# A change to a kernel

A Trainium2 kernel in raw Bass for eight cores. Each change is traced through the code before it is run; then its result is given, and at the end why.

## The inputs

From the reference program:

~~~python
kernel_name = 'mk_seq_preln_d1_jaxref_1024_e22fb6'
def setup_inputs(seed: int = 0):
    np.random.seed(seed)
    _w = jnp.asarray
    def _L0_attn_setup():
        import jax, jax.numpy as jnp
        import numpy as np
        import math
        D_MODEL, HEADS, KQ = (1024, 16, 64)
        B, S = (4, 2048)
        key = jax.random.key(seed)
        k0, k1, k2, k3, k4 = jax.random.split(key, 5)
        scale = D_MODEL ** (-0.5)
        return {'x_BSE': jax.random.normal(k0, (B, S, D_MODEL), dtype=jnp.float32), 'w_q': jax.random.normal(k1, (D_MODEL, HEADS, KQ), dtype=jnp.float32) * scale, 'w_k': jax.random.normal(k2, (D_MODEL, HEADS, KQ), dtype=jnp.float32) * scale, 'w_v': jax.random.normal(k3, (D_MODEL, HEADS, KQ), dtype=jnp.float32) * scale, 'w_o': jax.random.normal(k4, (D_MODEL, HEADS, KQ), dtype=jnp.float32) * scale}
    _L0_attn_in = _L0_attn_setup()
    def _L0_ffn_setup():
        import jax, jax.numpy as jnp
        import numpy as np
        N_HEADS = 4
        RAILS = 64
        RAIL_W = 16
        MULT = 4
        N_EMBD = RAILS * RAIL_W
        B, T = (4, 2048)
        key = jax.random.key(seed)
        k1, k2, k3, k4 = jax.random.split(key, 4)
        x = jax.random.normal(k1, (B, T, N_EMBD), dtype=jnp.float32)
        rail_maker = jax.random.normal(k2, (N_HEADS, RAILS, RAIL_W, RAIL_W), dtype=jnp.float32) * 0.02
        rail_up_proj = jax.random.normal(k3, (N_HEADS, RAILS, RAIL_W * MULT, RAIL_W), dtype=jnp.float32) * 0.02
        w_cproj = jax.random.normal(k4, (N_EMBD, N_EMBD * MULT * N_HEADS), dtype=jnp.float32) * 0.02
        return {'x': x, 'rail_maker': rail_maker, 'rail_up_proj': rail_up_proj, 'w_cproj': w_cproj}
    _L0_ffn_in = _L0_ffn_setup()
    _d = {
        "L0_attn_x_BSE": _L0_attn_in["x_BSE"],
        "L0_attn_w_q": _L0_attn_in["w_q"],
        "L0_attn_w_k": _L0_attn_in["w_k"],
        "L0_attn_w_v": _L0_attn_in["w_v"],
        "L0_attn_w_o": _L0_attn_in["w_o"],
        "L0_ffn_rail_maker": _L0_ffn_in["rail_maker"],
        "L0_ffn_rail_up_proj": _L0_ffn_in["rail_up_proj"],
        "L0_ffn_w_cproj": _L0_ffn_in["w_cproj"],
    }
    _x0 = _d["L0_attn_x_BSE"]
    _d["L0_attn_x_BSE"] = jax.random.normal(jax.random.fold_in(jax.random.key(seed), 1), (16, 2048, 1024), dtype=_x0.dtype)
    del _x0
    return _d
~~~

## The kernel

This version passes the check below. Parts that the changes do not touch are left out, as marked.

~~~python
import numpy as np
import ml_dtypes
import concourse.bass as bass
import concourse.mybir as mybir
from concourse.bass_utils import run_bass_kernel_spmd
F32 = mybir.dt.float32
BF16 = mybir.dt.bfloat16
AF = mybir.ActivationFunctionType
ALU = mybir.AluOpType
AX = mybir.AxisListType
S = 2048
E = 1024
NCH = 8
NPAIR = 8
MSHIFT = 60.0
STEPS = [(b, kt) for b in range(4) for kt in range(4 * b + 4)]
NST = len(STEPS)
NIT = NPAIR * NST
DIAG = [i for i, (b, kt) in enumerate(STEPS) if kt >= 4 * b]
BLOCK_END = {i: b for i, (b, kt) in enumerate(STEPS) if kt == 4 * b + 3}
NU = 64
SB = 16512
O_X = 0
O_R = (65536, 98304)
O_SL = (131072, 147456)
O_P = 163840
O_DN = 172032
O_W = 180224
O_STG = 188416
O_XC = 196608
O_MEAN = 204800
O_RS = 206848
O_CONST = 208896
UNIT_MM = {"K": 8, "Q": 8, "V": 32, "NK": 1, "NQ": 1, "BC": 2, "RL": 16, "M": 8, "E": 8, "O": 8}
UNIT_COST = {"K": 4, "Q": 4, "V": 1.3, "NK": 4, "NQ": 4, "BC": 1, "RL": 1, "M": 4, "E": 4, "O": 4}
def pair_units(s, p):
    names = ["K0", "Q0", "K1", "Q1", "NK0", "NQ0", "V0", "K2", "Q2", "NK1", "NQ1", "V1",
             "K3", "Q3", "NK2", "NQ2", "V2", "NK3", "NQ3", "V3"]
    return [(nm[:-1], s, p, int(nm[-1])) for nm in names] + [("BC", s, p, 0)]
def plan(s):
    if s == 0:
        before = []
        names = ["M0", "E0", "M1", "E1", "K0", "Q0", "V0", "M2", "E2", "K1", "Q1", "NK0", "NQ0", "V1",
                 "M3", "E3", "K2", "Q2", "NK1", "NQ1", "V2", "K3", "Q3", "NK2", "NQ2", "NK3", "NQ3", "V3"]
        for nm in names:
            before.append((nm[:-1], s, 0, int(nm[-1])))
        before.append(("BC", s, 0, 0))
    else:
        before = pair_units(s, 0)
    by_step = []
    for p in range(NPAIR - 1):
        us = pair_units(s, p + 1)
        if s == 0 and p == 0:
            us = us + [("RL", 0, 0, i) for i in range(8)]
        items = [(u, j) for u in us for j in range(UNIT_MM[u[0]])]
        total = sum(UNIT_COST[u[0]] for u, j in items)
        width = [512 - 128 * max(0, kt - 4 * b) for b, kt in STEPS]
        chunks = [[] for _ in STEPS]
        done, t, upto = 0.0, 0, width[0] / sum(width)
        for u, j in items:
            while done / total >= upto and t < NST - 1:
                t += 1
                upto += width[t] / sum(width)
            chunks[t].append((u, j))
            done += UNIT_COST[u[0]]
        by_step += chunks
    own = [[] for _ in STEPS]
    for i in range(64):
        own[12 + i * 12 // 64].append((("O", s, 0, i // 8), i % 8))
        own[24 + i * 8 // 64].append((("O", s, 1, i // 8), i % 8))
    for i in range(32):
        own[32 + i * 8 // 32].append((("O", s, 2, i // 8), i % 8))
    own[35] += [(("M", s, 1, 0), j) for j in range(8)]
    own[38] += [(("E", s, 1, 0), j) for j in range(8)]
    by_step += own
    behind = [("O", s, 2, ec) for ec in range(4, 8)] + [("O", s, 3, ec) for ec in range(4)]
    behind += [("M", s, 1, 1)] + [("O", s, 3, ec) for ec in range(4, 8)] + [("E", s, 1, 1)]
    return before, by_step, behind
PLAN = [plan(0), plan(1)]
UID = {}
# ... lines 81 to 83 left out
        UID[_u] = len(UID)
    for _c in _st:
        for _u, _j in _c:
            if _j == 0:
                UID[_u] = len(UID)
    for _u in _h:
        UID[_u] = len(UID)
NF = len(UID)
def ln_index(s, second, sp):
    return 4 * (2 * s + second) + sp
FF_NORMS = [
    {0: (0, 1, 2), 1: (0, 1, 3), 6: (1, 0, 0), 12: (1, 0, 1), 18: (1, 0, 2), 24: (1, 0, 3)},
    {0: (1, 1, 2), 1: (1, 1, 3)},
]
LN_ORDER = [(s, second, sp) for s in range(2) for second in range(2) for sp in range(4)]
LI = {}
for _s in range(2):
    for _k in sorted(FF_NORMS[_s]):
        LI[FF_NORMS[_s][_k]] = len(LI)
def build_program():
    nc = bass.Bass("TRN2", target_bir_lowering=False)
    xt = nc.dram_tensor("xt", [2, E, S], F32, kind="ExternalInput").ap()
    wqkv = nc.dram_tensor("wqkv", [NPAIR, 3, 128, 1024], F32, kind="ExternalInput").ap()
    wo = nc.dram_tensor("wo", [128, 8192], F32, kind="ExternalInput").ap()
    wcp = nc.dram_tensor("wcp", [16, 128, 8192], F32, kind="ExternalInput").ap()
    mkT = nc.dram_tensor("mkT", [128, 1024], F32, kind="ExternalInput").ap()
    upT = nc.dram_tensor("upT", [128, 4096], F32, kind="ExternalInput").ap()
    y = nc.dram_tensor("y", [2, E, S], F32, kind="ExternalOutput").ap()
    wcpb = nc.dram_tensor("wcpb", [16, 128, 8192], BF16, kind="Internal").ap()
    wob = nc.dram_tensor("wob", [128, 8192], BF16, kind="Internal").ap()
    railsd = nc.dram_tensor("railsd", [128, 4096], BF16, kind="Internal").ap()
# ... lines 115 to 128 left out
    def sb(name, shape, dt, off):
        return nc.alloc_sbuf_tensor_at(name, shape, dt, offset=SB + off)
    xbuf = sb("xbuf", [128, 16384], F32, O_X)
    lnt = [sb("ln1_0", [128, 16384], BF16, O_R[0]), sb("ln1_1", [128, 16384], BF16, O_R[1])]
    avt = [sb("avt_0", [128, 16384], BF16, O_R[1]), sb("avt_1", [128, 16384], BF16, O_R[0])]
    ln2 = [sb("ln2_0", [128, 16384], BF16, O_R[0]), sb("ln2_1", [128, 16384], BF16, O_R[1])]
    mkb = sb("mkb", [128, 1024], BF16, O_R[1] + 12288)
    upb = sb("upb", [128, 4096], BF16, O_R[1] + 14336)
    railt = sb("railt", [128, 4096], BF16, O_R[1] + 22528)
    qs = [sb("qs%d" % i, [128, 2048], BF16, O_SL[i]) for i in range(2)]
    ks = [sb("ks%d" % i, [128, 2048], BF16, O_SL[i] + 4096) for i in range(2)]
    vs = [sb("vs%d" % i, [128, 4096], BF16, O_SL[i] + 8192) for i in range(2)]
    wot = [sb("wot%d" % i, [128, 8192], BF16, O_SL[i]) for i in range(2)]
    wff = [sb("wff%d" % i, [128, 8192], BF16, O_SL[i]) for i in range(2)]
    pt = [sb("pt%d" % i, [128, 1024], BF16, O_P + 2048 * i) for i in range(4)]
    dt_ = [sb("dt%d" % i, [128, 512], F32, O_DN + 4096 * i) for i in range(2)]
    nt = [sb("nt%d" % i, [128, 512], F32, O_DN + 4096 * i + 2048) for i in range(2)]
    hT = [sb("hT0", [128, 4096], BF16, O_P), sb("hT1", [128, 4096], BF16, O_DN)]
    wk = sb("wk", [128, 1024], BF16, O_W)
    wq = sb("wq", [128, 1024], BF16, O_W + 2048)
    wv = sb("wv", [128, 1024], BF16, O_W + 4096)
    sq = [sb("sq%d" % i, [128, 512], BF16, O_W + 6144 + 1024 * i) for i in range(2)]
    rails = sb("rails", [128, 4096], BF16, O_W)
    stg = [sb("stg%d" % i, [128, 512], F32, O_STG + 2048 * i) for i in range(4)]
    xc = sb("xc", [128, 4096], BF16, O_XC)
    mean = sb("mean", [128, 512], F32, O_MEAN)
    rs = sb("rs", [128, 512], F32, O_RS)
    mask2 = sb("mask2", [128, 256], BF16, O_CONST)
    onesm = sb("onesm", [128, 128], BF16, O_CONST + 512)
    ind = sb("ind", [128, 2], BF16, O_CONST + 768)
    crow = sb("crow", [128, 4], F32, O_CONST + 800)
    bias = [sb("bias%d" % i, [128, 8], F32, O_CONST + 832 + 32 * i) for i in range(2)]
    nmx = sb("nmx", [2, 8], F32, O_CONST + 896)
    kmx = sb("kmx", [2, 1], F32, O_CONST + 928)
# ... lines 163 to 166 left out
    psS = nc.alloc_psum_tensor("psS", [128, 2048], F32)
    psA = nc.alloc_psum_tensor("psA", [128, 1024], F32)
    psF = nc.alloc_psum_tensor("psF", [128, 1024], F32)
    def fbank(uid):
        return psF[:, 512 * (uid % 2):512 * (uid % 2) + 512]
    def cbank(n):
        b = n % 3
        return psF[:, 0:512] if b == 2 else psA[:, 512 * b:512 * b + 512]
    lbank = psF[:, 512:1024]
    from contextlib import ExitStack
    stack = ExitStack()
    def sem(name):
        return stack.enter_context(nc.semaphore(name))
    consts_in = sem("consts_in")
    crow_set = sem("crow_set")
    ones_set = sem("ones_set")
    mkup_in = sem("mkup_in")
    rail_st = sem("rail_st")
    rail_ld = sem("rail_ld")
    wob_st = sem("wob_st")
    wo_in = sem("wo_in")
    wcp_st = [sem("wcp_st%d" % i) for i in range(4)]
    w_in = {"K": sem("wk_in"), "Q": sem("wq_in"), "V": sem("wv_in")}
    wff_in = [sem("wff_in0"), sem("wff_in1")]
    x_in = [sem("x_in%d" % i) for i in range(4)]
    st_in = [sem("st_in%d" % i) for i in range(4)]
    y_out = [sem("y_out%d" % i) for i in range(4)]
    f_mm = sem("f_mm")
    f_out = [sem("f_out0"), sem("f_out1")]
    sq_ev = sem("sq_ev")
    km_ev = sem("km_ev")
    pr_ev = sem("pr_ev")
    lpr_ev = sem("lpr_ev")
    bd_ev = sem("bd_ev")
# ... lines 201 to 208 left out
    ln_cast = sem("ln_cast")
    ln_sq = sem("ln_sq")
    l_mm = sem("l_mm")
    l_mean = sem("l_mean")
    l_var = sem("l_var")
    ln_log = sem("ln_log")
    ln_rs = sem("ln_rs")
    ln_sub = sem("ln_sub")
    ln_done = sem("ln_done")
    r_mm = sem("r_mm")
    gelu = sem("gelu")
    c_mm = sem("c_mm")
    c_add = sem("c_add")
    def slot(s, p):
        return (s + p) % 2
    def wff_of(s, g):
        return wff[(slot(s, 7) + g) % 2]
    def ends(chunk):
        return [u for u, j in chunk if j == UNIT_MM[u[0]] - 1]
    def ln_src(key, c):
        s, second, sp = key
        if s == 1 and not second:
            return stg[c % 4][:]
        return xbuf[:, c * 2048 + sp * 512:c * 2048 + sp * 512 + 512]
    def ln_dst(key, c):
        s, second, sp = key
        t = ln2[s] if second else lnt[s]
        return t[:, c * 2048 + sp * 512:c * 2048 + sp * 512 + 512]
    def diag_index(T):
        return (T // NST) * len(DIAG) + DIAG.index(T % NST)
    def width(it):
        b, kt = STEPS[it % NST]
        return 512 - 128 * max(0, kt - 4 * b)
    def block_index(s, it):
        if 0 <= it < NIT and it % NST in BLOCK_END:
            return (s * NPAIR + it // NST) * 4 + BLOCK_END[it % NST]
        return None
    def wait_unit_out(eng, u):
        eng.wait_ge(f_out[UID[u] % 2], UID[u] // 2 + 1)
    def wait_unit_mm(eng, u):
        eng.wait_ge(f_mm, UID[u] + 1)
    def wait_mean_mm(eng, key):
        if ("M",) + key in UID:
            wait_unit_mm(eng, ("M",) + key)
        else:
            eng.wait_ge(l_mm, 2 * LI[key] + 1)
    def wait_square_mm(eng, key):
        if ("E",) + key in UID:
            wait_unit_mm(eng, ("E",) + key)
        else:
            eng.wait_ge(l_mm, 2 * LI[key] + 2)
    def wait_var(eng, key):
        if ("E",) + key in UID:
            wait_unit_out(eng, ("E",) + key)
        else:
            eng.wait_ge(l_var, LI[key] + 1)
    def tensor(pe):
        def unit(u, j):
            kind, s, p, i = u
            uid = UID[u]
            ps = fbank(uid)
            n = s * NPAIR + p
            end = j == UNIT_MM[kind] - 1
            if j == 0:
                if uid >= 2:
                    pe.wait_ge(f_out[uid % 2], uid // 2)
                if kind in ("K", "Q", "V"):
                    if i == 0:
                        pe.wait_ge(w_in[kind], 16 * (n + 1))
                    if p == 0 and kind == "K":
                        pe.wait_ge(ln_done, 8 * ln_index(s, 0, i) + 8)
            if kind in ("K", "Q"):
                w = wk if kind == "K" else wq
                mm = pe.matmul(ps, w[:, 128 * j:128 * j + 128],
                               lnt[s][:, j * 2048 + i * 512:j * 2048 + i * 512 + 512],
                               start=(j == 0), stop=end)
            elif kind == "V":
                tt, c = divmod(j, 8)
                tok = c * 2048 + i * 512 + tt * 128
                mm = pe.matmul(ps[:, 128 * tt:128 * tt + 128], lnt[s][:, tok:tok + 128],
                               wv[:, 128 * c:128 * c + 128], start=(c == 0), stop=(c == 7))
            elif kind in ("NK", "NQ"):
                nn = n * 8 + 2 * i + (kind == "NQ")
                pe.wait_ge(sq_ev, nn + 1)
                mm = pe.matmul(ps[0:2, :], ind[:], sq[nn % 2][:], start=True, stop=True)
            elif kind == "BC":
                if j == 0:
                    pe.wait_ge(bd_ev, n + 1)
                mm = pe.matmul(ps[:, 4 * j:4 * j + 4], sel[:, 128 * j:128 * j + 128], bd[:, 0:4],
                               start=True, stop=True)
            elif kind == "RL":
                if i == 0 and j == 0:
                    pe.wait_ge(mkup_in, 32)
                g, t = divmod(j, 4)
                G = 4 * i + g
                mm = pe.matmul(ps[32 * t:32 * t + 32, 128 * g:128 * g + 128],
                               mkb[32 * t:32 * t + 32, 32 * G:32 * G + 32],
                               upb[32 * t:32 * t + 32, 128 * G:128 * G + 128],
                               start=True, stop=True, tile_position=(32 * t, 32 * t))
            elif kind == "O":
                if i == 0 and j == 0:
                    pe.wait_ge(wo_in, 16 * (s + 1))
                    pe.wait_ge(avt_ev, (s * NPAIR + 7) * 4 + p + 1)
                mm = pe.matmul(ps, wot[1 - slot(s, 7)][:, 1024 * j + 128 * i:1024 * j + 128 * i + 128],
                               avt[s][:, j * 2048 + p * 512:j * 2048 + p * 512 + 512],
                               start=(j == 0), stop=end)
            else:
                k = ln_index(s, p, i)
                if kind == "M":
                    pe.wait_ge(ln_cast, 8 * k + j + 1)
                else:
                    pe.wait_ge(ln_sq, 8 * k + j + 1)
                mm = pe.matmul(ps, onesm[:], xc[:, 512 * j:512 * j + 512], start=(j == 0), stop=end)
            if end:
                mm.then_inc(f_mm, 1)
        def scores(s, it):
            p, t = divmod(it, NST)
            b, kt = STEPS[t]
            T = s * NIT + it
# ... lines 328 to 336 left out
            for hh in range(2):
                mm = pe.matmul(
# ... lines 339 to 341 left out
                    start=True, stop=True)
            mm.then_inc(sc_mm, 1)
        def values(s, it):
            p, t = divmod(it, NST)
            b, kt = STEPS[t]
            T = s * NIT + it
# ... lines 348 to 368 left out
            if kt == 4 * b + 3:
                mm.then_inc(av_blk, 1)
        def rail(s, u, h):
            g, tt = divmod(u, 4)
            G = 2 * g + h
            c = G % 8
            qn = (s * NU + u) * 2 + h
            if qn > s * 2 * NU:
                pe.wait_ge(gelu, qn)
            else:
                pe.wait_ge(p_exp, (s + 1) * NIT)
                pe.wait_ge(rail_ld, 16 * (s + 1))
            if g < 4:
                pe.wait_ge(ln_done, 8 * ln_index(s, 1, tt) + c + 1)
            for t in range(4):
                mm = pe.matmul(psS[:, 512 * t:512 * t + 512],
                               rails[32 * t:32 * t + 32, 128 * G:128 * G + 128],
                               ln2[s][32 * t:32 * t + 32, c * 2048 + tt * 512:c * 2048 + tt * 512 + 512],
                               start=True, stop=True, tile_position=(32 * t, 0))
            mm.then_inc(r_mm, 1)
        def norm_sum(key, square):
            k = ln_index(*key)
            if square:
                pe.wait_ge(l_mean, LI[key] + 1)
            elif LI[key] > 0:
                pe.wait_ge(l_var, LI[key])
            for c in range(NCH):
                pe.wait_ge(ln_sq if square else ln_cast, 8 * k + c + 1)
                mm = pe.matmul(lbank, onesm[:], xc[:, 512 * c:512 * c + 512],
                               start=(c == 0), stop=(c == 7))
            mm.then_inc(l_mm, 1)
        pe.wait_ge(consts_in, 64)
        for s in range(2):
            before, by_step, behind = PLAN[s]
            if s == 1:
                pe.wait_ge(c_add, NU * NCH)
                pe.wait_ge(l_var, 6)
            for u in before:
                for j in range(UNIT_MM[u[0]]):
                    unit(u, j)
            for it in range(NIT + 2):
                if it < NIT:
                    scores(s, it)
                    for u, j in by_step[it]:
                        unit(u, j)
                if it >= 2:
                    values(s, it - 2)
            for u in behind:
                for j in range(UNIT_MM[u[0]]):
                    unit(u, j)
            rail(s, 0, 0)
            rail(s, 0, 1)
# ... lines 421 to 424 left out
            for u in range(NU):
                g, tt = divmod(u, 4)
                if tt == 0:
                    pe.wait_ge(wff_in[(slot(s, 7) + g) % 2], 16 * (8 * s + g // 2 + 1))
                for ec in range(NCH):
                    if ec == 2 and u - 1 in FF_NORMS[s]:
                        norm_sum(FF_NORMS[s][u - 1], True)
# ... lines 432 to 435 left out
                    if ec == 7 and u in FF_NORMS[s]:
                        norm_sum(FF_NORMS[s][u], False)
                    n = (s * NU + u) * NCH + ec
                    if n >= 3:
                        pe.wait_ge(c_add, n - 2)
                    for f in range(8):
                        if ec == 0 and f % 4 == 0:
                            pe.wait_ge(gelu, 2 * (s * NU + u) + 1 + f // 4)
                        mm = pe.matmul(cbank(n),
                                       wff_of(s, g)[:, 1024 * ec + 128 * f:1024 * ec + 128 * f + 128],
                                       hT[u % 2][:, 512 * f:512 * f + 512],
                                       start=(f == 0), stop=(f == 7))
                    mm.then_inc(c_mm, 1)
    def scalar(act):
        def cast(key, c):
            s, second, sp = key
            k = ln_index(*key)
            if c == 0:
                if k > 0:
                    wait_square_mm(act, LN_ORDER[k - 1])
                if second:
                    wait_unit_out(act, ("O", s, sp, 7))
                    wait_unit_out(act, ("O", s, sp, 6))
                elif s == 0:
                    act.wait_ge(x_in[sp], 32)
            if s == 1 and not second:
                m = 16 * sp + c
                act.wait_ge(st_in[m % 4], 16 * (m // 4 + 1))
            act.copy(xc[:, 512 * c:512 * c + 512], ln_src(key, c)).then_inc(ln_cast, 1)
        def mean_out(key, ps, out):
            k = ln_index(*key)
            wait_mean_mm(act, key)
            if k > 0:
                act.wait_ge(ln_done, 8 * k)
            act.copy(mean[:], ps)
            act.activation(rs[:], ps, AF.Square).then_inc(out, 1)
        def rstd(key):
            k = ln_index(*key)
            wait_var(act, key)
            act.activation(rs[:], rs[:], AF.Ln, bias=crow[:, 0:1]).then_inc(ln_log, 1)
            act.wait_ge(ln_log, k + 1)
            act.activation(rs[:], rs[:], AF.Exp, scale=-0.5).then_inc(ln_rs, 1)
        def unit(u):
            kind, s, p, i = u
            uid = UID[u]
            if kind == "K":
                wait_unit_mm(act, u)
                act.copy(ks[slot(s, p)][:, 512 * i:512 * i + 512], fbank(uid)).then_inc(f_out[uid % 2], 1)
            elif kind == "M":
                mean_out((s, p, i), fbank(uid), f_out[uid % 2])
        def bound(s, p):
            n = s * NPAIR + p
            act.wait_ge(pr_ev, n + 1)
            act.activation(lpr[:], pr[:], AF.Ln).then_inc(lpr_ev, 1)
            act.wait_ge(lpr_ev, n + 1)
            act.activation(bd[:], lpr[:], AF.Exp, scale=0.5).then_inc(bd_ev, 1)
        def exps(s, it):
            p, t = divmod(it, NST)
            b, kt = STEPS[t]
            T = s * NIT + it
# ... lines 496 to 500 left out
            for hh in range(2):
                ex = act.activation(
                    pt[T % 4][:, 512 * hh + 512 - w:512 * hh + 512],
                    psS[:, (T % 2) * 1024 + 512 * hh + 512 - w:(T % 2) * 1024 + 512 * hh + 512],
                    AF.Exp, bias=bias[n % 2][:, 4 * hh + b:4 * hh + b + 1], scale=0.125)
            ex.then_inc(p_exp, 1)
        def den_out(bi):
            act.wait_ge(av_blk, bi + 1)
            if bi >= 2:
                act.wait_ge(avt_ev, bi - 1)
            act.copy(dt_[bi % 2][0:64, :], psA[64:128, 0:512])
            act.copy(dt_[bi % 2][64:128, :], psA[0:64, 512:1024]).then_inc(d_cp, 1)
        def gelus(s, u, h):
            qn = (s * NU + u) * 2 + h
            act.wait_ge(r_mm, qn + 1)
            if u == 1 and h == 0:
                act.wait_ge(avt_ev, (s + 1) * NPAIR * 4)
            act.activation(hT[u % 2][:, 2048 * h:2048 * h + 2048], psS[:], AF.Gelu).then_inc(gelu, 1)
        act.wait_ge(crow_set, 1)
        for s in range(2):
            before, by_step, behind = PLAN[s]
            for u in before:
                if u[0] == "M":
                    for c in range(NCH):
                        cast((s, 0, u[3]), c)
                if u[0] == "BC":
                    bound(s, 0)
                unit(u)
                if u[0] == "E":
                    rstd((s, 0, u[3]))
            for it in range(NIT + 2):
                p, t = divmod(it, NST)
                if it < NIT:
                    exps(s, it)
                    if p == 7 and 26 <= t < 34:
                        cast((s, 1, 0), t - 26)
                    for u in ends(by_step[it]):
                        unit(u)
                    if p < 7 and (("V", s, p + 1, 3), 16) in by_step[it]:
                        bound(s, p + 1)
                    if p == 7 and t == 39:
                        rstd((s, 1, 0))
                bi = block_index(s, it - 2)
                if bi is not None:
                    den_out(bi)
            for c in range(NCH):
                cast((s, 1, 1), c)
            for u in behind:
                unit(u)
            rstd((s, 1, 1))
            gelus(s, 0, 0)
            gelus(s, 0, 1)
            for u in range(NU):
                if u - 1 in FF_NORMS[s]:
                    rstd(FF_NORMS[s][u - 1])
                if u in FF_NORMS[s]:
                    for c in range(NCH):
                        cast(FF_NORMS[s][u], c)
                if u + 1 < NU:
# ... lines 560 to 563 left out
    def vector(dve):
        def squares(key):
            k = ln_index(*key)
            wait_mean_mm(dve, key)
            for c in range(NCH):
                dve.tensor_mul(xc[:, 512 * c:512 * c + 512], xc[:, 512 * c:512 * c + 512],
                               xc[:, 512 * c:512 * c + 512]).then_inc(ln_sq, 1)
        def variance(key, ps, out):
            wait_square_mm(dve, key)
            if ("M",) + key in UID:
                wait_unit_out(dve, ("M",) + key)
            else:
                dve.wait_ge(l_mean, LI[key] + 1)
            dve.tensor_tensor(rs[:], ps, rs[:], ALU.subtract).then_inc(out, 1)
        def normed(key, c0, n):
            s, second, sp = key
            k = ln_index(*key)
            if c0 == 0:
                dve.wait_ge(ln_rs, k + 1)
            lag = min(2, n - 1)
            for i in range(n + lag):
                c = c0 + i
                if i < n:
                    if s == 1 and not second:
                        m = 16 * sp + 8 + c
                        dve.wait_ge(st_in[m % 4], 16 * (m // 4 + 1))
                    if 8 * k + c >= 4:
                        dve.wait_ge(ln_done, 8 * k + c - 3)
                    dve.tensor_tensor(stg[c % 4][:], ln_src(key, c), mean[:], ALU.subtract).then_inc(ln_sub, 1)
                c -= lag
                if c >= c0:
                    dve.wait_ge(ln_sub, 8 * k + c + 1)
                    dve.tensor_tensor(ln_dst(key, c), stg[c % 4][:], rs[:], ALU.mult).then_inc(ln_done, 1)
        def unit(u):
            kind, s, p, i = u
            uid = UID[u]
            ps = fbank(uid)
            out = f_out[uid % 2]
            n = s * NPAIR + p
            if kind == "Q":
                wait_unit_mm(dve, u)
                dve.tensor_copy(qs[slot(s, p)][:, 512 * i:512 * i + 512], ps).then_inc(out, 1)
            elif kind == "V":
                wait_unit_mm(dve, u)
                vv = vs[slot(s, p)][:, 1024 * i:1024 * i + 1024].rearrange("p (t c) -> p t c", c=256)
                pv = ps.rearrange("p (t c) -> p t c", c=128)
                dve.tensor_copy(vv[:, :, 0:64], pv[:, :, 0:64])
                dve.tensor_copy(vv[:, :, 192:256], pv[:, :, 64:128]).then_inc(out, 1)
            elif kind in ("NK", "NQ"):
                wait_unit_mm(dve, u)
                col = i + 4 * (kind == "NK")
                dve.reduce_max(nmx[:, col:col + 1], ps[0:2, :], axis=AX.X).then_inc(out, 1)
                if kind == "NQ" and i == 3:
                    wait_unit_out(dve, ("NK", s, p, 3))
                    wait_unit_out(dve, ("NQ", s, p, 3))
                    dve.reduce_max(kmx[:], nmx[:, 4:8], axis=AX.X).then_inc(km_ev, 1)
                    dve.wait_ge(km_ev, n + 1)
                    dve.tensor_scalar(pr[:], nmx[:, 0:4], kmx[:, 0:1], 1e-18,
                                      ALU.mult, ALU.max).then_inc(pr_ev, 1)
            elif kind == "BC":
                wait_unit_mm(dve, u)
                dve.tensor_scalar(bias[n % 2][:], ps[:, 0:8], -0.125, MSHIFT,
                                  ALU.mult, ALU.add).then_inc(out, 1)
            elif kind == "RL":
                wait_unit_mm(dve, u)
                dve.tensor_copy(railt[:, 512 * i:512 * i + 512], ps).then_inc(out, 1)
            elif kind == "O":
                wait_unit_mm(dve, u)
                if i == 0:
                    dve.wait_ge(x_in[p], 32 * (s + 1))
                xx = xbuf[:, i * 2048 + p * 512:i * 2048 + p * 512 + 512]
                dve.tensor_add(xx, xx, ps).then_inc(out, 1)
            elif kind == "M":
                squares((s, p, i))
            elif kind == "E":
                variance((s, p, i), ps, out)
        def mask(s, it):
            T = s * NIT + it
            w = width(it)
            dve.wait_ge(p_exp, T + 1)
            pv = pt[T % 4].ap().rearrange("p (h q) -> p h q", h=2)[:, :, 512 - w:640 - w]
            dve.tensor_tensor(pv, pv, mask2.ap().rearrange("p (h q) -> p h q", h=2),
                              ALU.mult).then_inc(p_mask, 1)
        def num_out(bi):
            dve.wait_ge(av_blk, bi + 1)
            if bi >= 2:
                dve.wait_ge(avt_ev, bi - 1)
            dve.tensor_copy(nt[bi % 2][0:64, :], psA[0:64, 0:512])
            dve.tensor_copy(nt[bi % 2][64:128, :], psA[64:128, 512:1024]).then_inc(n_cp, 1)
        def den_reciprocal(bi, r):
            if r == 0:
                dve.wait_ge(d_cp, bi + 1)
            dve.reciprocal(dt_[bi % 2][:, 128 * r:128 * r + 128],
                           dt_[bi % 2][:, 128 * r:128 * r + 128]).then_inc(d_rc, 1)
        dve.memset(crow[:, 0:1], 1e-5).then_inc(crow_set, 1)
        dve.wait_ge(consts_in, 64)
        for s in range(2):
            before, by_step, behind = PLAN[s]
            for u in before:
                unit(u)
                if u[0] == "E":
                    normed((s, 0, u[3]), 0, 8)
            for it in range(NIT + 2):
                if it >= 1 and (it - 1) % NST in DIAG and it - 1 < NIT:
                    mask(s, it - 1)
                if it < NIT:
                    for u in ends(by_step[it]):
                        unit(u)
                bi = block_index(s, it - 2)
                if bi is not None:
                    num_out(bi)
# ... lines 675 to 678 left out
            for j, u in enumerate(behind):
                if j < 4:
                    den_reciprocal((s + 1) * NPAIR * 4 - 1, j)
                unit(u)
                if j < 8:
                    normed((s, 1, 0), j, 1)
            for u in range(NU):
                for ec in range(NCH):
                    n = (s * NU + u) * NCH + ec
                    g, tt = divmod(u, 4)
                    xx = xbuf[:, ec * 2048 + tt * 512:ec * 2048 + tt * 512 + 512]
                    dve.wait_ge(c_mm, n + 1)
                    dve.tensor_add(xx, xx, cbank(n)).then_inc(c_add, 1)
# ... lines 692 to 701 left out
    def gpsimd(gp):
        def w_load(kind, n):
            i = ("K", "Q", "V").index(kind)
            gp.dma_start((wk, wq, wv)[i][:], wqkv[n % NPAIR, i]).then_inc(w_in[kind], 16)
        def square(u):
            kind, s, p, i = u
            nn = (s * NPAIR + p) * 8 + 2 * i + (kind == "Q")
            wait_unit_out(gp, u)
            if nn >= 2:
                n2, r2 = divmod(nn - 2, 8)
                wait_unit_mm(gp, ("NQ" if r2 % 2 else "NK", n2 // NPAIR, n2 % NPAIR, r2 // 2))
            src = (ks if kind == "K" else qs)[slot(s, p)][:, 512 * i:512 * i + 512]
            gp.tensor_tensor(sq[nn % 2][:], src, src, ALU.mult).then_inc(sq_ev, 1)
        def unit(u):
            kind, s, p, i = u
            if kind in ("K", "Q"):
                square(u)
            if kind in ("K", "Q", "V") and i == 3 and p < 7:
                wait_unit_mm(gp, u)
                w_load(kind, s * NPAIR + p + 1)
        def product(s, bi):
            gp.wait_ge(d_rc, 4 * bi + 4)
            gp.wait_ge(n_cp, bi + 1)
            p, b = divmod(bi - s * NPAIR * 4, 4)
            if s == 0 and p == 3 and b == 0:
                gp.wait_ge(rail_st, 16)
            gp.tensor_tensor(avt[s][:, p * 2048 + b * 512:p * 2048 + b * 512 + 512],
                             nt[bi % 2][:], dt_[bi % 2][:], ALU.mult).then_inc(avt_ev, 1)
        for kind in ("K", "Q", "V"):
            w_load(kind, 0)
        for s in range(2):
            before, by_step, behind = PLAN[s]
            for i in range(2):
                vv = vs[i].ap().rearrange("p (t c) -> p t c", c=256)
                gp.memset(vv[:, :, 64:192], 1.0).then_inc(ones_set, 1)
            for u in before:
                unit(u)
            if s == 0:
                gp.dma_start(mkb[:], mkT).then_inc(mkup_in, 16)
                gp.dma_start(upb[:], upT).then_inc(mkup_in, 16)
            for it in range(NIT):
                p, t = divmod(it, NST)
                for u in ends(by_step[it]):
                    unit(u)
                if s == 0 and t in (6, 26):
                    i = 2 * p + (t == 26)
                    if i >= 4:
                        gp.wait_ge(wcp_st[i % 4], 16 * (i // 4))
                    gp.dma_start(wcpb[i], wcp[i]).then_inc(wcp_st[i % 4], 16)
                if s == 0 and p == 0 and t == 16:
                    gp.dma_start(wob, wo).then_inc(wob_st, 16)
                bi = block_index(s, it - 6)
                if bi is not None:
                    product(s, bi)
            product(s, (s + 1) * NPAIR * 4 - 1)
            if s == 0:
                gp.wait_ge(r_mm, 2 * NU)
                for kind in ("K", "Q", "V"):
                    w_load(kind, NPAIR)
                gp.wait_ge(c_mm, NU * NCH)
    def sync(sy):
        for dst, src in [(onesm, h_onesm), (mask2, h_mask), (ind, h_ind), (sel, h_sel)]:
            sy.dma_start(dst[:], src.ap()).then_inc(consts_in, 16)
        def x_load(s, sp):
            xv = xbuf.ap().rearrange("p (c t) -> p c t", t=2048)
            xr = xt[s].rearrange("(c p) t -> p c t", p=128)
            for h in range(2):
                sy.dma_start(xv[:, 4 * h:4 * h + 4, 512 * sp:512 * sp + 512],
                             xr[:, 4 * h:4 * h + 4, 512 * sp:512 * sp + 512]).then_inc(x_in[sp], 16)
        def stage(key, second_time, c):
            sp = key[2]
            k = ln_index(*key)
            m = 16 * sp + 8 * second_time + c
            if second_time:
                if c < 4:
                    sy.wait_ge(ln_cast, 8 * k + c + 5)
                else:
                    sy.wait_ge(ln_done, 8 * k + c - 3)
            elif c < 4:
                sy.wait_ge(ln_done, 8 * (k - 1) + c + 5)
            else:
                sy.wait_ge(ln_cast, 8 * k + c - 3)
            sy.dma_start(stg[m % 4][:], xt[1, 128 * c:128 * c + 128, 512 * sp:512 * sp + 512]
                         ).then_inc(st_in[m % 4], 16)
        def wff_load(s, g):
            sy.wait_ge(wcp_st[g % 4], 16 * (g // 4 + 1))
            sy.dma_start(wff_of(s, g)[:], wcpb[g]).then_inc(wff_in[(slot(s, 7) + g) % 2], 16)
        for sp in range(4):
            x_load(0, sp)
        for s in range(2):
            before, by_step, behind = PLAN[s]
# ... lines 793 to 806 left out
            for u in range(NU):
                g, tt = divmod(u, 4)
                if tt == 0 and 1 <= g < 15:
                    sy.wait_ge(c_mm, (s * NU + u) * NCH)
                    wff_load(s, g + 1)
                if u in FF_NORMS[s] and FF_NORMS[s][u][1] == 0:
# ... lines 813 to 817 left out
                if g == 15:
                    for ec in range(NCH):
                        sy.wait_ge(c_add, (s * NU + u) * NCH + ec + 1)
                        sy.dma_start(y[s, 128 * ec:128 * ec + 128, 512 * tt:512 * tt + 512],
                                     xbuf[:, ec * 2048 + tt * 512:ec * 2048 + tt * 512 + 512]
# ... lines 823 to 839 left out
_NC_CACHE = {}
def _get_nc():
    if "nc" not in _NC_CACHE:
        _NC_CACHE["nc"] = build_program()
    return _NC_CACHE["nc"]
def _host_layouts(w_q, w_k, w_v, w_o, rail_maker, rail_up_proj, w_cproj):
    def by_pair(w):
        w = np.asarray(w, dtype=np.float32).reshape(8, 128, 8, 128)
        return w.transpose(2, 1, 0, 3).reshape(NPAIR, 128, 1024)
# ... lines 849 to 887 left out
~~~

## The check

Each version is built for the chip and then run in the instruction-level simulator with its race detector on. The run must end, and the outputs must be finite and agree with the reference within bounds. A version can fail by a data race, a semaphore race, a deadlock, NaN or inf, wrong values, a read of memory that it has not written, or a refusal by the build. The simulator fills memory that was never written with NaN and refuses most reads of bytes that still belong to an earlier tile.

## Change 1, to the kernel above

~~~diff
--- before.py
+++ after.py
@@ -40,8 +40,8 @@
 def plan(s):
     if s == 0:
         before = []
-        names = ["M0", "E0", "M1", "E1", "K0", "Q0", "V0", "M2", "E2", "K1", "Q1", "NK0", "NQ0", "V1",
-                 "M3", "E3", "K2", "Q2", "NK1", "NQ1", "V2", "K3", "Q3", "NK2", "NQ2", "NK3", "NQ3", "V3"]
+        names = ["K0", "Q0", "V0", "K1", "Q1", "NK0", "NQ0", "V1", "K2", "Q2", "NK1", "NQ1", "V2",
+                 "K3", "Q3", "NK2", "NQ2", "NK3", "NQ3", "V3"]
         for nm in names:
             before.append((nm[:-1], s, 0, int(nm[-1])))
         before.append(("BC", s, 0, 0))
@@ -90,12 +90,12 @@
         UID[_u] = len(UID)
 NF = len(UID)
 def ln_index(s, second, sp):
-    return 4 * (2 * s + second) + sp
+    return 4 * (2 * s + second) + sp - 4
 FF_NORMS = [
     {0: (0, 1, 2), 1: (0, 1, 3), 6: (1, 0, 0), 12: (1, 0, 1), 18: (1, 0, 2), 24: (1, 0, 3)},
     {0: (1, 1, 2), 1: (1, 1, 3)},
 ]
-LN_ORDER = [(s, second, sp) for s in range(2) for second in range(2) for sp in range(4)]
+LN_ORDER = [(s, second, sp) for s in range(2) for second in range(2) for sp in range(4)][4:]
 LI = {}
 for _s in range(2):
     for _k in sorted(FF_NORMS[_s]):
@@ -135,6 +135,10 @@
     mkb = sb("mkb", [128, 1024], BF16, O_R[1] + 12288)
     upb = sb("upb", [128, 4096], BF16, O_R[1] + 14336)
     railt = sb("railt", [128, 4096], BF16, O_R[1] + 22528)
+    nxc = [sb("nxc%d" % i, [128, 4096], BF16, O_R[1] + 16384 * i) for i in range(2)]
+    nsq = [sb("nsq%d" % i, [128, 4096], BF16, O_R[1] + 16384 * i + 8192) for i in range(2)]
+    nst = [sb("nst%d" % i, [128, 512], F32, O_P + 2048 * i) for i in range(8)]
+    nrs = [sb("nrs%d" % i, [128, 512], F32, O_STG + 2048 * i) for i in range(2)]
     qs = [sb("qs%d" % i, [128, 2048], BF16, O_SL[i]) for i in range(2)]
     ks = [sb("ks%d" % i, [128, 2048], BF16, O_SL[i] + 4096) for i in range(2)]
     vs = [sb("vs%d" % i, [128, 4096], BF16, O_SL[i] + 8192) for i in range(2)]
@@ -188,7 +192,7 @@
     wcp_st = [sem("wcp_st%d" % i) for i in range(4)]
     w_in = {"K": sem("wk_in"), "Q": sem("wq_in"), "V": sem("wv_in")}
     wff_in = [sem("wff_in0"), sem("wff_in1")]
-    x_in = [sem("x_in%d" % i) for i in range(4)]
+    x_in = [sem("x_in%d" % i) for i in range(8)]
     st_in = [sem("st_in%d" % i) for i in range(4)]
     y_out = [sem("y_out%d" % i) for i in range(4)]
     f_mm = sem("f_mm")
@@ -215,6 +219,17 @@
     ln_rs = sem("ln_rs")
     ln_sub = sem("ln_sub")
     ln_done = sem("ln_done")
+    n_cast = sem("n_cast")
+    n_sq = sem("n_sq")
+    n_mean = sem("n_mean")
+    n_sqr = sem("n_sqr")
+    n_msq = sem("n_msq")
+    n_var = sem("n_var")
+    n_log = sem("n_log")
+    n_rs = sem("n_rs")
+    n_sub = sem("n_sub")
+    n_mul = sem("n_mul")
+    n_mulg = sem("n_mulg")
     r_mm = sem("r_mm")
     gelu = sem("gelu")
     c_mm = sem("c_mm")
@@ -243,6 +258,11 @@
         if 0 <= it < NIT and it % NST in BLOCK_END:
             return (s * NPAIR + it // NST) * 4 + BLOCK_END[it % NST]
         return None
+    NV = 6
+    def n_mean_bank(sp):
+        return psS[:, 512 * sp:512 * sp + 512]
+    def n_sqr_bank(sp):
+        return psA[:, 512 * (sp % 2):512 * (sp % 2) + 512]
     def wait_unit_out(eng, u):
         eng.wait_ge(f_out[UID[u] % 2], UID[u] // 2 + 1)
     def wait_unit_mm(eng, u):
@@ -275,7 +295,10 @@
                 if kind in ("K", "Q", "V"):
                     if i == 0:
                         pe.wait_ge(w_in[kind], 16 * (n + 1))
-                    if p == 0 and kind == "K":
+                    if p == 0 and kind == "K" and s == 0:
+                        pe.wait_ge(n_mul, NV * (i + 1))
+                        pe.wait_ge(n_mulg, (NCH - NV) * (i + 1))
+                    elif p == 0 and kind == "K":
                         pe.wait_ge(ln_done, 8 * ln_index(s, 0, i) + 8)
             if kind in ("K", "Q"):
                 w = wk if kind == "K" else wq
@@ -397,13 +420,30 @@
                 mm = pe.matmul(lbank, onesm[:], xc[:, 512 * c:512 * c + 512],
                                start=(c == 0), stop=(c == 7))
             mm.then_inc(l_mm, 1)
+        def first_sums(sp):
+            if sp >= 2:
+                pe.wait_ge(n_var, sp - 1)
+            for c in range(NCH):
+                pe.wait_ge(n_cast, NCH * sp + c + 1)
+                mm = pe.matmul(n_mean_bank(sp), onesm[:], nxc[sp % 2][:, 512 * c:512 * c + 512],
+                               start=(c == 0), stop=(c == 7))
+                if c == 7:
+                    mm.then_inc(n_mean, 1)
+                pe.wait_ge(n_sq, NCH * sp + c + 1)
+                mm = pe.matmul(n_sqr_bank(sp), onesm[:], nsq[sp % 2][:, 512 * c:512 * c + 512],
+                               start=(c == 0), stop=(c == 7))
+            mm.then_inc(n_sqr, 1)
         pe.wait_ge(consts_in, 64)
         for s in range(2):
             before, by_step, behind = PLAN[s]
             if s == 1:
                 pe.wait_ge(c_add, NU * NCH)
                 pe.wait_ge(l_var, 6)
+            else:
+                first_sums(0)
             for u in before:
+                if s == 0 and u[0] == "K" and u[3] < 3:
+                    first_sums(u[3] + 1)
                 for j in range(UNIT_MM[u[0]]):
                     unit(u, j)
             for it in range(NIT + 2):
@@ -456,8 +496,6 @@
                 if second:
                     wait_unit_out(act, ("O", s, sp, 7))
                     wait_unit_out(act, ("O", s, sp, 6))
-                elif s == 0:
-                    act.wait_ge(x_in[sp], 32)
             if s == 1 and not second:
                 m = 16 * sp + c
                 act.wait_ge(st_in[m % 4], 16 * (m // 4 + 1))
@@ -516,18 +554,46 @@
             if u == 1 and h == 0:
                 act.wait_ge(avt_ev, (s + 1) * NPAIR * 4)
             act.activation(hT[u % 2][:, 2048 * h:2048 * h + 2048], psS[:], AF.Gelu).then_inc(gelu, 1)
+        def first_casts(sp, h):
+            act.wait_ge(x_in[2 * sp + h], 16)
+            if sp >= 2 and h == 0:
+                act.wait_ge(n_mean, sp - 1)
+                act.wait_ge(n_sqr, sp - 1)
+            for c in range(4 * h, 4 * h + 4):
+                xs = xbuf[:, c * 2048 + sp * 512:c * 2048 + sp * 512 + 512]
+                act.copy(nxc[sp % 2][:, 512 * c:512 * c + 512], xs).then_inc(n_cast, 1)
+                act.activation(nsq[sp % 2][:, 512 * c:512 * c + 512], xs, AF.Square).then_inc(n_sq, 1)
+        def first_mean(sp):
+            act.wait_ge(n_mean, sp + 1)
+            if sp >= 2:
+                act.wait_ge(n_mul, NV * (sp - 1))
+                act.wait_ge(n_mulg, (NCH - NV) * (sp - 1))
+            act.activation(nrs[sp % 2][:], n_mean_bank(sp), AF.Square).then_inc(n_msq, 1)
+        def first_rstd(sp):
+            act.wait_ge(n_var, sp + 1)
+            act.activation(nrs[sp % 2][:], nrs[sp % 2][:], AF.Ln, bias=crow[:, 0:1]).then_inc(n_log, 1)
+            act.wait_ge(n_log, sp + 1)
+            act.activation(nrs[sp % 2][:], nrs[sp % 2][:], AF.Exp, scale=-0.5).then_inc(n_rs, 1)
         act.wait_ge(crow_set, 1)
+        act.copy(crow[:, 1:2], crow[:, 0:1])
+        first_casts(0, 0)
+        first_casts(0, 1)
+        first_mean(0)
+        for sp in range(4):
+            if sp < 3:
+                first_casts(sp + 1, 0)
+            first_rstd(sp)
+            if sp < 3:
+                first_casts(sp + 1, 1)
+                first_mean(sp + 1)
+            unit(("K", 0, 0, sp))
         for s in range(2):
             before, by_step, behind = PLAN[s]
             for u in before:
-                if u[0] == "M":
-                    for c in range(NCH):
-                        cast((s, 0, u[3]), c)
                 if u[0] == "BC":
                     bound(s, 0)
-                unit(u)
-                if u[0] == "E":
-                    rstd((s, 0, u[3]))
+                if s == 1:
+                    unit(u)
             for it in range(NIT + 2):
                 p, t = divmod(it, NST)
                 if it < NIT:
@@ -630,7 +696,8 @@
             elif kind == "O":
                 wait_unit_mm(dve, u)
                 if i == 0:
-                    dve.wait_ge(x_in[p], 32 * (s + 1))
+                    dve.wait_ge(x_in[2 * p], 16 * (s + 1))
+                    dve.wait_ge(x_in[2 * p + 1], 16 * (s + 1))
                 xx = xbuf[:, i * 2048 + p * 512:i * 2048 + p * 512 + 512]
                 dve.tensor_add(xx, xx, ps).then_inc(out, 1)
             elif kind == "M":
@@ -655,14 +722,40 @@
                 dve.wait_ge(d_cp, bi + 1)
             dve.reciprocal(dt_[bi % 2][:, 128 * r:128 * r + 128],
                            dt_[bi % 2][:, 128 * r:128 * r + 128]).then_inc(d_rc, 1)
+        def first_norm(sp):
+            dve.wait_ge(n_mean, sp + 1)
+            if sp >= 1:
+                dve.wait_ge(n_mul, NV * sp)
+                dve.wait_ge(n_mulg, (NCH - NV) * sp)
+                dve.wait_ge(x_in[2 * sp], 16)
+                dve.wait_ge(x_in[2 * sp + 1], 16)
+            else:
+                dve.wait_ge(x_in[0], 16)
+                dve.wait_ge(x_in[1], 16)
+            for i in range(NCH):
+                c = (i + NV) % NCH
+                dve.tensor_tensor(nst[c][:], xbuf[:, c * 2048 + sp * 512:c * 2048 + sp * 512 + 512],
+                                  n_mean_bank(sp), ALU.subtract).then_inc(n_sub, 1)
+                if i == 1:
+                    dve.wait_ge(n_msq, sp + 1)
+                    dve.wait_ge(n_sqr, sp + 1)
+                    dve.tensor_tensor(nrs[sp % 2][:], n_sqr_bank(sp), nrs[sp % 2][:],
+                                      ALU.subtract).then_inc(n_var, 1)
+            dve.wait_ge(n_rs, sp + 1)
+            for c in range(NV):
+                if c % 3 == 0:
+                    dve.wait_ge(n_sub, NCH * sp + NCH - NV + c + 3)
+                dve.tensor_tensor(lnt[0][:, c * 2048 + sp * 512:c * 2048 + sp * 512 + 512], nst[c][:],
+                                  nrs[sp % 2][:], ALU.mult).then_inc(n_mul, 1)
         dve.memset(crow[:, 0:1], 1e-5).then_inc(crow_set, 1)
         dve.wait_ge(consts_in, 64)
+        first_norm(0)
         for s in range(2):
             before, by_step, behind = PLAN[s]
             for u in before:
+                if s == 0 and u[0] == "K" and u[3] < 3:
+                    first_norm(u[3] + 1)
                 unit(u)
-                if u[0] == "E":
-                    normed((s, 0, u[3]), 0, 8)
             for it in range(NIT + 2):
                 if it >= 1 and (it - 1) % NST in DIAG and it - 1 < NIT:
                     mask(s, it - 1)
@@ -727,6 +820,13 @@
                 gp.wait_ge(rail_st, 16)
             gp.tensor_tensor(avt[s][:, p * 2048 + b * 512:p * 2048 + b * 512 + 512],
                              nt[bi % 2][:], dt_[bi % 2][:], ALU.mult).then_inc(avt_ev, 1)
+        def first_products(sp):
+            gp.wait_ge(n_rs, sp + 1)
+            gp.wait_ge(n_sub, NCH * sp + NCH - NV)
+            for c in range(NV, NCH):
+                gp.tensor_tensor(lnt[0][:, c * 2048 + sp * 512:c * 2048 + sp * 512 + 512], nst[c][:],
+                                 nrs[sp % 2][:], ALU.mult).then_inc(n_mulg, 1)
+        gp.wait_ge(x_in[1], 16)
         for kind in ("K", "Q", "V"):
             w_load(kind, 0)
         for s in range(2):
@@ -734,7 +834,11 @@
             for i in range(2):
                 vv = vs[i].ap().rearrange("p (t c) -> p t c", c=256)
                 gp.memset(vv[:, :, 64:192], 1.0).then_inc(ones_set, 1)
+            if s == 0:
+                first_products(0)
             for u in before:
+                if s == 0 and u[0] == "K" and u[3] < 3:
+                    first_products(u[3] + 1)
                 unit(u)
             if s == 0:
                 gp.dma_start(mkb[:], mkT).then_inc(mkup_in, 16)
@@ -767,7 +871,7 @@
             xr = xt[s].rearrange("(c p) t -> p c t", p=128)
             for h in range(2):
                 sy.dma_start(xv[:, 4 * h:4 * h + 4, 512 * sp:512 * sp + 512],
-                             xr[:, 4 * h:4 * h + 4, 512 * sp:512 * sp + 512]).then_inc(x_in[sp], 16)
+                             xr[:, 4 * h:4 * h + 4, 512 * sp:512 * sp + 512]).then_inc(x_in[2 * sp + h], 16)
         def stage(key, second_time, c):
             sp = key[2]
             k = ln_index(*key)
~~~

### Trace

1. Diff, hunk by hunk.
- `plan(0)`: M and E units leave `before`, so UIDs shift.
- `ln_index` falls by 4 and `LN_ORDER` loses its first 4 entries.
- New SBUF views: `nxc`/`nsq` in O_R[1], `nst` over O_P and O_DN, `nrs` over `stg[0..1]`.
- `x_in` grows to 8, and eleven `n_*` semaphores are added.
- Banks: `n_mean_bank(sp)` is one psS bank per sp, `n_sqr_bank` alternates the psA banks.
- PE: the K gate for s=0, and `first_sums`.
- ACT: `cast` loses its x wait. `first_casts`, `first_mean`, `first_rstd` and a `crow[:, 1:2]` copy are added, and K0..K3 move into a new loop.
- DVE: the O waits on x are split, and `first_norm` is added.
- GpSimd: `first_products`, and a wait on `x_in[1]`.
- SP: `x_load` increments per half.

2. Do the renumbered norms stay consistent? (0,1,sp) gives k=0..3, (1,0,sp) 4..7, (1,1,sp) 8..11. `LN_ORDER[k - 1]` at k=1 is (0,1,0), the right predecessor. `stage` runs at k>=4, where `8 * (k - 1) + c + 5` starts at 29 and is positive. At k=0 `cast` and `mean_out` skip their reuse waits, and `xc`, `mean` and `rs` have had no earlier user. `wait_ge(l_var, 6)` counts LI, which is unchanged. The lines left out in scalar, vector and sync may use `ln_done`; nothing is assumed of them.

3. Does `x_in` count right? Each of the 8 semaphores gets 16 per sequence. The early waits ask for 16, and O asks `16 * (s + 1)` on both halves. One DMA is in flight per semaphore, as the Trainium skill's DMA page advises. The s=1 load sits in left-out lines.

4. SBUF overlaps. `nxc0` covers bytes 0-8191 of O_R[1], `nsq0` 8192-16383, `nxc1` 16384-24575, `nsq1` 24576-32767, over `avt_0`, `mkb`, `upb` and `railt`. Can the `mkb` DMA land while PE still reads `nsq0`? GpSimd issues it after `wait_unit_mm(gp, u)` for V3, and PE matmuls complete in program order, with `first_sums(3)` ahead of K2. That closes it. `nst` ends at 163840+16384=180224=O_W. `pt` reuse follows scores, which PE issues after K3's `n_mul` 24 and `n_mulg` 8. `nrs` under `stg` is freed by the same gate: DVE waits for Q3's matmul before any `normed`.

5. Sum operands, sp=0. ACT writes `nxc[0]` and `nsq[0]`, and PE waits `n_cast` c+1 and `n_sq` c+1. `n_mean` becomes 1 at c=7 and `n_sqr` 1 after it. The two open groups lie in different banks (psS and psA), so neither `start` clears the other's bits. For sp=2 ACT waits `n_mean` 1 and `n_sqr` 1 before rewriting buffer 0, and PE waits `n_var` 1 before psA bank 0. For sp=3 the counts are 2, 2 and 2. These hold.

6. `nst` and `nrs`. DVE subtracts in order c=6,7,0..5. GpSimd waits `n_sub` 8sp+2, which is exactly c=6,7. DVE waits 8sp+5 before c=0..2 and 8sp+8 before c=3..5, so each same-engine read follows a completion. Rewriting waits `n_mul` 6sp and `n_mulg` 2sp. `nrs[sp % 2]`: Square, then `n_msq`, subtract, `n_var`, Ln, `n_log`, Exp, `n_rs`, with a wait at each hop. At sp=2 the Square waits `n_mul` 6 and `n_mulg` 2, the last readers of slot 0; at sp=3 it waits 12 and 4.

7. Deadlock, first trip. UIDs are K0=0, Q0=1, V0=2, K1=3, Q1=4, NK0=5, NQ0=6, V1=7, K2=8. PE runs sums 0, sums 1, K0. Sums 1 need ACT's casts(1,1), after rstd(0), which needs DVE's `n_var` 1, fed by sums 0 and mean 0. K0 needs 6 and 2 products, fed by `n_rs` 1. ACT then evacuates K0. DVE's norm(1) waits `n_rs` 2, which ACT gives after K0. Q0 comes behind it and frees `f_out[1]` for K1.

8. Middle trip. Sums 2 follow V0, whose bank needs only K0's evacuation. K1 needs `n_mul` 12 and `n_mulg` 4. NK0 needs `sq_ev` 1, which GpSimd gives after products(1). NQ0 needs Q1 out, behind norm(2), which needs `n_rs` 3; ACT gives it after K1, not after NQ0. GpSimd's K1 square waits for NK0, but products(2) comes before it.

9. Last trip. Sums 3 follow V1 and need `n_cast` 32, given after rstd(2). K2 needs 18 and 6, and bank 0 from NQ0, which DVE handles before norm(3). ACT then does K2, rstd(3), K3. Products(3) follow the Q1 square, which waits only for NQ0. K3 gets 24 and 8. No cycle appears. K0..K3 are not evacuated twice, since the old loop calls `unit` only for `s == 1`.

10. Legality. GpSimd touches only SBUF. Each DVE subtract has one PSUM input. `crow[:, 1:2]` is inside a four-column tile, ACT reads column 0 after `crow_set`, and no printed line uses column 1.

11. PSUM sharing. ACT's Square and DVE's first subtract both read `n_mean_bank(sp)` after `n_mean` sp+1. Does anything order them? DVE waits `n_msq` only at i==1, after two subtracts, so no line does. The Trainium skill's PSUM page says that two engines reading one bank and quadrant together collide on the chip. Both accesses are reads of finished sums, so the bytes do not depend on order. A detector that requires a write would not report them; one that models read-read bank conflicts would. The printed lines do not settle which.

12. Other reuse of these banks: psS goes to scores only after K3's gate, which implies `n_sub` 32 and `n_msq` 4. psA goes to values after `n_var` 4 in the same chain.

13. Values. `onesm` averages as before, and variance is the mean of squares minus the squared mean, with eps in Ln's bias. Only bf16 rounding differs slightly.

14. Weighing. No write-read or write-write pair is left open, no cycle exists, and counts agree. The riskiest access is the double read of `n_mean_bank`. Its write is closed by `n_mean` and its reuse by K3's gate, while the read pair stays unordered. The forecast is a pass, with a data race through that bank conflict as the chief alternative.

Verdict before the run: it passes the check (chance of passing: 62 in 100).

### Result

The version failed with a data race.

~~~text
PsumBankConflict: PSUM bank conflict (core 0): DVE READ(psS) and the earlier Activation READ(psS) both use PSUM bank 0, partitions 0-31, and nothing orders them: the earlier instruction is Activation instruction #18 and engine DVE is only synchronized with Activation instructions through #16.
Prior Instruction I-19677 : ACT Activation out=[dt.float32@nrs0_65_set:[[512, 128], [1, 512]]] in=[dt.float32@psS_set:[[2048, 128], [1, 512]], 0, 1, 0] func=ActivationFunctionType.Square  update:S[n_msq]++1
Current Instruction I-22915 : DVE TensorTensor out=[dt.float32@nst6_63_set:[[512, 128], [1, 512]]] in=[dt.float32@xbuf_43_set+12288:[[16384, 128], [1, 512]], dt.float32@psS_set:[[2048, 128], [1, 512]]] op=AluOpType.subtract  update:S[n_sub]++1
~~~

## Trying a fix

Step 11 found this pair: the Activation `Square` that updates `n_msq` and DVE's first subtract into `nst6` both read psS bank 0 after `n_mean`. The repair must order them, so DVE's existing `n_msq` wait moves ahead of its first subtract.

~~~diff
--- before.py
+++ after.py
@@ -725,4 +725,5 @@
         def first_norm(sp):
             dve.wait_ge(n_mean, sp + 1)
+            dve.wait_ge(n_msq, sp + 1)
             if sp >= 1:
                 dve.wait_ge(n_mul, NV * sp)
@@ -738,5 +739,4 @@
                                   n_mean_bank(sp), ALU.subtract).then_inc(n_sub, 1)
                 if i == 1:
-                    dve.wait_ge(n_msq, sp + 1)
                     dve.wait_ge(n_sqr, sp + 1)
                     dve.tensor_tensor(nrs[sp % 2][:], n_sqr_bank(sp), nrs[sp % 2][:],
~~~

`n_msq` at sp+1 means that the Square of the same bank has completed, for all four values of sp, before any of the eight subtracts. `first_mean(sp)` needs only the finished sum and, from sp=2, products of norm sp-2, so the earlier wait adds no cycle. No count changes. A fault that the first report hid, likely around a left-out line, is the remaining risk; a pass is expected. Chance of passing: 82 in 100.

The patched version passed the check.

The run confirms that moving the `n_msq` wait closes the reported bank conflict and exposes no second fault; the patched version was not run on a chip. It cures the fault, giving up the overlap of the Square with two subtracts. Where the forecast says "needs only the finished sum", `first_mean(sp)` from sp=1 also stands behind `first_rstd(sp - 1)`. Instead, ACT could wait for `n_sub` 8sp+2 before the Square; no run tested that.

## Why change 1 failed

By the Trainium skill's PSUM page, two engines may not use one bank and quadrant at once, reads against reads included. Before the change ACT alone read the mean sum; DVE took `mean` from SBUF.

A chip would be harmed if the reads overlap: the page measured VectorE and ScalarE reads raising `PSUM_COLLISION`, with mostly wrong data for the readers. This kernel on a chip: not run.

The trace in hindsight. Step 11 found the exact pair and wrote that "no line does" order it, then went wrong at "Both accesses are reads of finished sums, so the bytes do not depend on order". The PSUM page it cited contradicts that claim: colliding reads return wrong data. Its doubt about the detector was fair, since the check's description does not name bank conflicts; the result shows that the check counts them, reads against reads included, among its data races. With no order found and the page including reads against reads, a failure by data race was the better forecast. Step 14 carried the mistake into the verdict, setting an unordered pair below a pass.

Step 9's "which waits only for NQ0" is loose: the Q1 square also has `wait_unit_out(gp, u)`, which NQ0's matmul already implies. Recounting `n_mul`, `n_mulg`, `n_sub` and the UIDs agrees with the trace. The patched version passed, so the finding that no cycle exists held with the earlier wait too.

To carry over. When a change lets two of TensorE, VectorE and ScalarE use one PSUM bank and quadrant, look for a wait that orders the two accesses, even where both only read; finished sums do not make the pair safe.
